# A change to a kernel

A Trainium2 kernel in raw Bass. Each change is traced through the code before it is run; then its result is given, and at the end why.

## The inputs

From the reference program:

~~~python
kernel_name = 'mk_seq_postln_d1_jaxref_r8_20f42c'
_drawn_inputs = setup_inputs
def setup_inputs(seed: int=0):
    np.random.seed(seed)
    _w = jnp.asarray
    def _L0_attn_setup():
        import jax, jax.numpy as jnp
        import numpy as np
        import math
        B, T, E = (1, 256, 128)
        H = 16
        D = E // H
        L = 64
        key = jax.random.key(seed)
        ks = jax.random.split(key, 7)
        s = lambda fan: 1.0 / math.sqrt(fan)
        return {'hidden_states': jax.random.normal(ks[0], (B, T, E), dtype=jnp.float32), 'Wq': jax.random.normal(ks[1], (E, E), dtype=jnp.float32) * s(E), 'Wk_down': jax.random.normal(ks[2], (L, E), dtype=jnp.float32) * s(E), 'Wv_down': jax.random.normal(ks[3], (L, E), dtype=jnp.float32) * s(E), 'q_to_latent': jax.random.normal(ks[4], (H, D, L), dtype=jnp.float32) * s(D), 'v_up': jax.random.normal(ks[5], (H, L, D), dtype=jnp.float32) * s(L), 'Wout': jax.random.normal(ks[6], (E, E), dtype=jnp.float32) * s(E)}
    _L0_attn_in = _L0_attn_setup()
    def _L0_ffn_setup():
        import jax, jax.numpy as jnp
        import numpy as np
        FP8_MAX = 448.0
        SCALE = 1.0
        _FP8_DTYPE = getattr(jnp, 'float8_e4m3fn', jnp.float16)
        def quantize_e4m3(t, scale):
            return jnp.clip(t / scale, -FP8_MAX, FP8_MAX).astype(_FP8_DTYPE)
        key = jax.random.key(seed)
        kx, kw = jax.random.split(key)
        B, N, C, F = (8, 512, 128, 128)
        x = jax.random.normal(kx, (B, N, C), dtype=jnp.float32)
        weight = jax.random.normal(kw, (F, C), dtype=jnp.float32) * 0.02
        bias = jnp.zeros((F,), dtype=jnp.float32)
        return {'x': x, 'weight': weight, 'bias': bias}
    _L0_ffn_in = _L0_ffn_setup()
    _d = {'L0_attn_hidden_states': _L0_attn_in['hidden_states'], 'L0_attn_Wq': _L0_attn_in['Wq'], 'L0_attn_Wk_down': _L0_attn_in['Wk_down'], 'L0_attn_Wv_down': _L0_attn_in['Wv_down'], 'L0_attn_q_to_latent': _L0_attn_in['q_to_latent'], 'L0_attn_v_up': _L0_attn_in['v_up'], 'L0_attn_Wout': _L0_attn_in['Wout'], 'L0_ffn_weight': _L0_ffn_in['weight'], 'L0_ffn_bias': _L0_ffn_in['bias']}
    _x0 = _d['L0_attn_hidden_states']
    _d['L0_attn_hidden_states'] = jax.random.normal(jax.random.fold_in(jax.random.key(seed), 1), (1, 2048, 128), dtype=_x0.dtype)
    del _x0
    return _d
def setup_inputs(seed=0):
    import zlib
    import numpy as np
    out = dict(_drawn_inputs(seed))
    spreads = {'L0_ffn_bias': (0.0, 0.1)}
    factors = {}
    for name, (base, spread) in spreads.items():
        noise = np.random.default_rng([zlib.crc32(name.encode()), seed]).standard_normal(out[name].shape)
        drawn = base * np.exp(spread * noise) if base else spread * noise
        out[name] = jnp.asarray(drawn.astype(out[name].dtype))
    for name, factor in factors.items():
        out[name] = (out[name] * factor).astype(out[name].dtype)
    return out
~~~

## The kernel

This version passes the check below. Parts that the changes do not touch are left out, as marked.

~~~python
import concourse.bass as bass
from concourse import mybir
from contextlib import ExitStack
def postln_block_kernel(nc, x, xT, wqT, wk_down, wv_down, q2lT, v_upT, woutT, ffn_wT, ffn_bias, out):
    f32, bf16, f16 = mybir.dt.float32, mybir.dt.bfloat16, mybir.dt.float16
    fp8 = mybir.dt.float8e4
    ALU, ACT, AX = mybir.AluOpType, mybir.ActivationFunctionType, mybir.AxisListType
    T, E = x.shape
    L = wk_down.shape[0]
    H = 16
    D = E // H
    BT = 128
    NB = T // BT
    CW = 512
    NC = T // CW
    BC = CW // BT
    PARTS = 3
    ROWS = PARTS * PARTS * D
    PAD = 96
    AUG = 128
    VW = 32
    HW = D + 1
    SCALE = 1.0 / 8.0
    EPS = 1e-5
    assert L == 64 and ROWS == 72
    S_TILES = [(i, c, min(CW, (i + 1) * BT - c * CW)) for i in range(NB) for c in range(i // BC + 1)]
    NS = len(S_TILES)
    DIAGONALS = [u for u, (i, c, w) in enumerate(S_TILES) if c == i // BC]
    GROUPS = [[j] for j in range(2 * BC)] + [[8, 9], [10, 11], [12, 13, 14, 15]]
    NG = len(GROUPS)
    def tiles_of(js):
        out = []
        for n, j in enumerate(js):
            c0 = j // BC
            for c in range(c0, NC):
                o = (j - BC * c0) * BT if c == c0 else 0
                out.append((j, c, o, (n * (NC - c0) + c - c0) * CW))
        return out
    TILES = [tiles_of(js) for js in GROUPS]
    FIRST = [sum(len(t) for t in TILES[:n]) for n in range(NG + 1)]
    NT = FIRST[NG]
    LAST_TILES, LAST_ENDS = [], []
    for c in range(NC):
        for j0 in range(0, BC * (c + 1), BC):
            LAST_TILES.append([(j, c, max(j - BC * c, 0) * BT, (j - j0) * CW) for j in range(j0, j0 + BC)])
        LAST_ENDS.append(len(LAST_TILES))
    LAST_NG = len(LAST_TILES)
    LAST_FIRST = [BC * n for n in range(LAST_NG + 1)]
    def layout(last):
        return (LAST_TILES, LAST_FIRST) if last else (TILES, FIRST)
    UNROLL = 3
    S_RING, T_RING, P_RING = 3, 3, 3
    EARLY = 20
    assert NS == NT and H % UNROLL == 1 and sorted(sum(GROUPS, [])) == list(range(NB))
    with ExitStack() as ctx:
        def sb(name, shape, dt=f32):
            return ctx.enter_context(nc.sbuf_tensor(name, shape, dt))
        def sem(name):
            return ctx.enter_context(nc.semaphore(name))
        x_sb = sb("x_sb", [BT, NB, E])
        xT_sb = sb("xT_sb", [E, T])
        wqT_sb = sb("wqT_sb", [E, E])
        wk_sb = sb("wk_sb", [L, E])
        wv_sb = sb("wv_sb", [L, E])
        q2l_sb = sb("q2l_sb", [L, E])
        vup_sb = sb("vup_sb", [L, E])
        wout_sb = sb("wout_sb", [E, E])
        wf_sb = sb("wf_sb", [E, E])
        bias_sb = sb("bias_sb", [BT, E])
        wkh_sb = sb("wkh_sb", [E, E])
        wvh_sb = sb("wvh_sb", [E, E])
        rest = sb("rest", [E, 2, CW])
        q_parts = sb("q_parts", [E, PARTS, T], bf16)
        k_parts = sb("k_parts", [E, PARTS, T], bf16)
        q_aug = sb("q_aug", [AUG, UNROLL, T], bf16)
        k_aug = sb("k_aug", [AUG, UNROLL, T], bf16)
        v_all = sb("v_all", [BT, NB, E])
        v_head = sb("v_head", [BT, UNROLL, NB, VW])
# ... lines 79 to 82 left out
        neg_max = sb("neg_max", [BT, NB])
        max_rest = sb("max_rest", [BT, NB])
        max_parts = sb("max_parts", [BT, PARTS, NB], bf16)
        max_rows = sb("max_rows", [PARTS * NB, BT], bf16)
        recip = sb("recip", [BT, NB, UNROLL])
        sel = sb("sel", [BT, BC, UNROLL * HW])
        ident_f = sb("ident_f", [BT, BT])
        ident_b = sb("ident_b", [BT, BT], bf16)
        mask = sb("mask", [BT, CW])
        masked_scores = sb("masked_scores", [BT, BC, CW])
        w8 = sb("w8", [E, 2, E], fp8)
        w_t = sb("w_t", [E, 4, E])
        w_q = sb("w_q", [E, E], bf16)
        heads_t = sb("heads_t", [E, NC, CW])
        z = sb("z", [BT, NB, E])
        y = sb("y", [BT, NB, E])
        y8 = sb("y8", [BT, NB, E], fp8)
        y_b = sb("y_b", [BT, NB, E], bf16)
        y_t = sb("y_t", [E, NC, CW], bf16)
        f_h = sb("f_h", [BT, NB, E], f16)
        stats = sb("stats", [BT, 2, NB, 6])
        mv = sb("mv", [BT, 2, NB, 2])
        dev = sb("dev", [BT, 2, NB])
        rstd = sb("rstd", [BT, 2, NB])
        shift = sb("shift", [BT, 2, NB])
        root = sb("root", [BT, 3, BC])
        eps = sb("eps", [BT, 1])
        s_bank = [ctx.enter_context(nc.psum_tensor(f"s_bank{n}", [BT, CW], f32)) for n in range(S_RING)]
        t_bank = [ctx.enter_context(nc.psum_tensor(f"t_bank{n}", [BT, CW], f32)) for n in range(T_RING)]
        o_bank = ctx.enter_context(nc.psum_tensor("o_bank", [BT, CW], f32))
        misc = ctx.enter_context(nc.psum_tensor("misc", [BT, CW], f32))
        turned = misc[:, 0:NB * UNROLL * HW].rearrange("p (b r) -> p b r", r=UNROLL * HW)
        max_t = misc[0:PARTS * NB, CW - BT // 2:].bitcast(bf16)
        q_dram = nc.dram_tensor("q_parts_dram", [E, PARTS, T], bf16, kind="Internal").ap()
        k_dram = nc.dram_tensor("k_parts_dram", [E, PARTS, T], bf16, kind="Internal").ap()
        k_weights_loaded = sem("k_weights_loaded")
        q_weights_loaded = sem("q_weights_loaded")
        v_weights_loaded = sem("v_weights_loaded")
        xT_loaded = [sem(f"xT_loaded{c}") for c in range(NC)]
        tail_loaded = sem("tail_loaded")
        constants = sem("constants")
        preset = sem("preset")
        k_folded = sem("k_folded")
        v_folded = sem("v_folded")
        k_folded_sb = sem("k_folded_sb")
        v_folded_sb = sem("v_folded_sb")
        projected = sem("projected")
        first_part = sem("first_part")
        rest_ready = sem("rest_ready")
        second_part = sem("second_part")
        third_part = sem("third_part")
# ... lines 134 to 137 left out
        def head_sems(name):
            return [sem(f"{name}{b}") for b in range(UNROLL)]
# ... lines 140 to 156 left out
        HEAD_SEMS = [cleared, qk_loaded, max_loaded, s_ready, s_reduced, max_ready, max_split, max_turned, max_copied,
# ... lines 158 to 164 left out
        heads_copied = sem("heads_copied")
        attn_ready = sem("attn_ready")
        z_ready = sem("z_ready")
        z_stats = sem("z_stats")
        z_moments = sem("z_moments")
        z_dev = sem("z_dev")
        z_inverted = sem("z_inverted")
        z_shift = sem("z_shift")
        y_ready = sem("y_ready")
        y_rounded = sem("y_rounded")
        yb_ready = sem("yb_ready")
        y_biased = sem("y_biased")
        y_turned = sem("y_turned")
        y_copied = sem("y_copied")
        ffn_ready = sem("ffn_ready")
        ffn_rounded = sem("ffn_rounded")
        r_ready = sem("r_ready")
        r_stats = sem("r_stats")
        r_moments = sem("r_moments")
        r_dev = sem("r_dev")
        r_inverted = sem("r_inverted")
        r_shift = sem("r_shift")
        out_ready = sem("out_ready")
        last_out_ready = sem("last_out_ready")
        weights_ready = sem("weights_ready")
        root_steps = sem("root_steps")
        stored = sem("stored")
        CONSTANTS, PRESETS = 11 + UNROLL, 2
        LOOPS = (H - 2) // UNROLL
        QK_LOADS, MAX_LOADS = 16 * (PARTS + 1), 16
        SPLIT_AFTER, TURN_MAX_AFTER = 7, 9
        block = ctx.enter_context(nc.Block())
        banks = t_bank + [o_bank]
        chunk_bank = s_bank + [o_bank]
        LAST = (H - 1) % UNROLL
        WEIGHT_STEPS = 9
        @block.sync
        def _(sp):
            def load_xT(c):
                cs = slice(c * CW, (c + 1) * CW)
                sp.dma_start(xT_sb[:, cs], xT[:, cs]).then_inc(xT_loaded[c], 16)
            sp.dma_start(wqT_sb[:], wqT).then_inc(q_weights_loaded, 16)
            load_xT(0)
            sp.dma_start(wk_sb[:], wk_down).then_inc(k_weights_loaded, 16)
            sp.dma_start(q2l_sb[:], q2lT).then_inc(k_weights_loaded, 16)
            for c in range(1, NC):
                load_xT(c)
            sp.dma_start(wv_sb[:], wv_down).then_inc(v_weights_loaded, 16)
            sp.dma_start(vup_sb[:], v_upT).then_inc(v_weights_loaded, 16)
            def store_parts(n):
                c, is_k = n // 2, n % 2
                cs = slice(c * CW, (c + 1) * CW)
                dst, src, done = (k_dram, k_parts, k_stored) if is_k else (q_dram, q_parts, q_stored)
                sp.wait_ge(third_part, n + 1)
                sp.dma_start(dst[:, :, cs], src[:, :, cs]).then_inc(done[c], 16)
            def load_head(h, b, cs, done):
                width, size = cs.stop - cs.start, PARTS * D
                k_rows = k_dram[bass.ds(h * D, D), :, cs].rearrange("d j t -> (d j) t").rearrange("(o r) t -> o r t", o=1)
                sp.dma_start(k_aug[0:ROWS, b, cs], k_rows.broadcast_to([PARTS, size, width])).then_inc(done, 16)
                for i in range(PARTS):
                    q_rows = q_dram[bass.ds(h * D, D), i:i + 1, cs]
                    sp.dma_start(q_aug[i * size:(i + 1) * size, b, cs],
                                 q_rows.broadcast_to([D, PARTS, width])).then_inc(done, 16)
            def load_chunk(c):
                sp.wait_ge(q_stored[c], 16)
                sp.wait_ge(k_stored[c], 16)
                load_head(0, 0, slice(c * CW, (c + 1) * CW), chunk_loaded[c])
            def load_max(b):
                sp.wait_ge(max_copied[b], 1)
                sp.dma_start(q_aug[PAD:PAD + PARTS, b, :], max_rows[:]).then_inc(max_loaded[b], 16)
# ... lines 235 to 243 left out
            sp.wait_ge(constants, CONSTANTS)
            load_head(1, 1, slice(0, T), qk_loaded[1])
            load_max(0)
            def step(h, b, more):
                nxt, old = (b + 1) % UNROLL, (b + 2) % UNROLL
                if more:
                    sp.wait_ge(t_exped[b], FIRST[2] + 1)
                    sp.wait_ge(p_used[b], 2)
                    sp.wait_ge(v_ready[nxt], 1)
                    for sems in HEAD_SEMS:
                        sp.sem_clear(sems[old])
                    sp.sem_inc(cleared[b], 1)
                    load_head(h + 2, old, slice(0, T), qk_loaded[old])
                load_max(nxt)
            with sp.Fori(0, (H - 1) // UNROLL - 1) as it:
# ... lines 259 to 262 left out
            for c in range(NC):
                cs = slice(c * CW, (c + 1) * CW)
                if c < NC - 1:
                    sp.wait_ge(out_ready, c + 1)
                else:
                    sp.wait_ge(last_out_ready, 1)
                sp.dma_start(out[cs, :].rearrange("(b p) e -> p b e", p=BT),
                             z[:, c * BC:(c + 1) * BC, :]).then_inc(stored, 16)
            sp.wait_ge(stored, 16 * NC)
        @block.gpsimd
        def _(pool):
# ... lines 274 to 286 left out
            pool.wait_ge(constants, 6)
            pool.memset(eps[:], EPS).then_inc(constants, 1)
            pool.wait_ge(constants, 7)
            pool.memset(q_aug[64:128, 1:UNROLL, :].bitcast(f32), 0.0).then_inc(constants, 1)
# ... lines 291 to 305 left out
            def copy_values(h, b):
                pool.tensor_copy(v_head[:, b, :, b * HW:b * HW + D], v_all[:, :, bass.ds(h * D, D)]).then_inc(v_ready[b], 1)
            def split_max(b, first=False):
                done = max_split[b]
                pool.wait_ge(max_ready[b], 1)
                if not first:
                    pool.wait_ge(max_turned[(b + 2) % UNROLL], 1)
                pool.tensor_copy(max_parts[:, 0, :], neg_max[:]).then_inc(done, 1)
                pool.wait_ge(done, 1)
                pool.tensor_tensor(max_rest[:], neg_max[:], max_parts[:, 0, :], ALU.subtract).then_inc(done, 1)
                pool.wait_ge(done, 2)
                pool.tensor_copy(max_parts[:, 1, :], max_rest[:]).then_inc(done, 1)
                pool.wait_ge(done, 3)
                pool.tensor_tensor(max_parts[:, 2, :], max_rest[:], max_parts[:, 1, :], ALU.subtract).then_inc(done, 1)
            def mask_group(b, n, last=False):
                tiles, start = layout(last)
                for k, (j, c, o, col) in enumerate(tiles[n]):
                    if c == j // BC:
                        pool.wait_ge(t_exped[b], start[n] + k + 1)
                        d = probs[:, (b * NG + n) % P_RING, col + o:col + o + BT]
                        pool.affine_select(out=d, in_=d, compare_op=ALU.is_ge, fill=0.0, base=0,
                                           pattern=[[1, BT]], channel_multiplier=-1).then_inc(masked[b], 1)
            pool.wait_ge(values_copied, NC)
            copy_values(0, 0)
            split_max(0, first=True)
            mask_group(0, 0)
            mask_group(0, 1)
            def step(h, b, last_next=False):
                nxt, old = (b + 1) % UNROLL, (b + 2) % UNROLL
                pool.wait_ge(p_used[old], NG)
                copy_values(h + 1, nxt)
                for n in range(2, NG):
                    mask_group(b, n)
                    if n == SPLIT_AFTER:
                        split_max(nxt)
                mask_group(nxt, 0, last_next)
                mask_group(nxt, 1, last_next)
            with pool.Fori(0, LOOPS) as it:
                for k in range(UNROLL):
                    step(it * UNROLL + k, k)
            for h in range(LOOPS * UNROLL, H - 1):
                step(h, h % UNROLL, h + 2 == H)
            steps = [0]
            def root_step(ins):
                ins.then_inc(root_steps, 1)
                steps[0] += 1
                pool.wait_ge(root_steps, steps[0])
            def invert_deviation(c):
                cs = slice(c * BC, (c + 1) * BC)
                v, a, g = root[:, 0, :], root[:, 1, :], rstd[:, 0, cs]
                pool.wait_ge(z_moments, c + 1)
                root_step(pool.tensor_scalar(v, mv[:, 0, cs, 1], EPS, None, ALU.add))
                root_step(pool.tensor_scalar(g.bitcast(mybir.dt.int32), v.bitcast(mybir.dt.int32), -0.5,
                                             float(0x5F3759DF), ALU.mult, ALU.add))
                for k in range(3):
                    root_step(pool.tensor_tensor(a, g, g, ALU.mult))
                    root_step(pool.tensor_tensor(a, a, v, ALU.mult))
                    root_step(pool.tensor_scalar(a, a, -0.5, 1.5, ALU.mult, ALU.add))
                    ins = pool.tensor_tensor(g, g, a, ALU.mult)
                    if k < 2:
                        root_step(ins)
                ins.then_inc(z_inverted, 1)
            for n in range(2, LAST_NG):
                mask_group(LAST, n, True)
                if n == LAST_ENDS[2] - 1:
                    invert_deviation(0)
            for c in range(NC):
                pool.wait_ge(y_ready, c + 1)
                pool.wait_ge(y_rounded, c + 1)
                for t in range(c * BC, (c + 1) * BC):
                    ins = pool.tensor_tensor(y[:, t, :], y[:, t, :], bias_sb[:], ALU.add)
                ins.then_inc(y_biased, 1)
        @block.scalar
        def _(act):
            def part(n, p):
                c = n // 2
                return (k_parts if n % 2 else q_parts)[:, p, c * CW:(c + 1) * CW]
            def take_first(n):
                act.wait_ge(projected, n + 1)
                act.activation(part(n, 0), banks[n % 4][:], ACT.Copy).then_inc(first_part, 1)
            def take_second(n):
                act.wait_ge(rest_ready, n + 1)
                act.activation(part(n, 1), rest[:, n % 2, :], ACT.Copy).then_inc(second_part, 1)
            take_first(0)
            act.wait_ge(k_folded, 1)
            act.activation(wkh_sb[:], misc[:, 0:E], ACT.Copy, scale=SCALE).then_inc(k_folded_sb, 1)
            take_second(0)
            take_first(1)
            take_second(1)
            for n in range(2, 2 * NC):
                take_first(n)
# ... lines 397 to 405 left out
            def exp_group(b, n, first=False, last=False):
                if n >= P_RING:
                    act.wait_ge(p_used[b], n - P_RING + 1)
                elif not first:
                    act.wait_ge(p_used[(b + 2) % UNROLL], NG + n - P_RING + 1)
                tiles, start = layout(last)
                for k, (j, c, o, col) in enumerate(tiles[n]):
                    u = start[n] + k
                    act.wait_ge(t_ready[b], u + 1)
                    act.activation(probs[:, (b * NG + n) % P_RING, col + o:col + CW],
                                   t_bank[(b * NT + u) % T_RING][:, o:CW], ACT.Exp).then_inc(t_exped[b], 1)
            def copy_max(b, first=False):
                if not first:
                    act.wait_ge(max_loaded[(b + 2) % UNROLL], MAX_LOADS)
                act.wait_ge(max_turned[b], 1)
                act.activation(max_rows[:], max_t, ACT.Copy).then_inc(max_copied[b], 1)
            def copy_sums(b):
                act.wait_ge(p_used[b], NG)
                act.activation(ctx_sb[:], o_bank[:], ACT.Copy).then_inc(o_copied[b], 1)
# ... lines 425 to 427 left out
            def step(b, last_next=False):
                nxt = (b + 1) % UNROLL
                for n in range(2, NG):
                    exp_group(b, n)
                    if n == TURN_MAX_AFTER:
                        copy_max(nxt)
                exp_group(nxt, 0, last=last_next)
                if b == UNROLL - 1:
                    copy_sums(b)
                exp_group(nxt, 1, last=last_next)
            with act.Fori(0, LOOPS) as it:
                for k in range(UNROLL):
                    step(k)
            for h in range(LOOPS * UNROLL, H - 1):
                step(h % UNROLL, h + 2 == H)
            for n in range(1, LAST_NG):
                if n >= 2:
                    exp_group(LAST, n, last=True)
                if n in LAST_ENDS:
                    c = LAST_ENDS.index(n)
                    act.wait_ge(p_used[LAST], n)
                    act.activation(ctx_sb[:, c * BT:(c + 1) * BT], chunk_bank[c][:, 0:BT],
                                   ACT.Copy).then_inc(sums_copied, 1)
            def deviation(c, which, moments, done):
                cs = slice(c * BC, (c + 1) * BC)
                act.wait_ge(moments, c + 1)
                act.activation(dev[:, which, cs], mv[:, which, cs, 1], ACT.Sqrt, bias=eps[:]).then_inc(done, 1)
            def copy_heads(c):
                act.wait_ge(heads_turned, c + 1)
                act.activation(heads_t[:, c, :], chunk_bank[c][:], ACT.Copy).then_inc(heads_copied, 1)
            def copy_y(c):
                act.wait_ge(y_turned, c + 1)
                act.activation(y_t[:, c, :], chunk_bank[c][:, 0:CW // 2].bitcast(bf16), ACT.Copy).then_inc(y_copied, 1)
            def round_ffn(c):
                act.wait_ge(ffn_ready, c + 1)
                act.activation(f_h[:, c * BC:(c + 1) * BC, :].rearrange("p b e -> p (b e)"), chunk_bank[c][:],
                               ACT.Copy).then_inc(ffn_rounded, 1)
            def norm(c, which, src, dst, inverted, shifted, steps, done):
                act.wait_ge(inverted, c + 1)
                act.wait_ge(shifted, steps)
                for t in range(c * BC, (c + 1) * BC):
                    ins = act.activation(dst[:, t, :], src[:, t, :], ACT.Identity, bias=shift[:, which, t:t + 1],
                                         scale=rstd[:, which, t:t + 1])
                ins.then_inc(done, 1)
            def first_norm(c):
                norm(c, 0, z, y, z_inverted, z_shift, c, y_ready)
            def second_norm(c):
                norm(c, 1, y, z, r_inverted, r_shift, c + 1, out_ready)
            def widen_y(c):
                act.wait_ge(y_rounded, c + 1)
                act.activation(y_b[:, c * BC:(c + 1) * BC, :], y8[:, c * BC:(c + 1) * BC, :],
                               ACT.Copy).then_inc(yb_ready, 1)
            deviation(1, 0, z_moments, z_dev)
            copy_y(0)
            first_norm(1)
            copy_heads(3)
            round_ffn(0)
            deviation(2, 0, z_moments, z_dev)
            widen_y(1)
            copy_y(1)
            first_norm(2)
            round_ffn(1)
            deviation(0, 1, r_moments, r_dev)
            widen_y(2)
            copy_y(2)
            deviation(3, 0, z_moments, z_dev)
            round_ffn(2)
            first_norm(3)
            deviation(1, 1, r_moments, r_dev)
            widen_y(3)
            copy_y(3)
            second_norm(0)
            round_ffn(3)
            deviation(2, 1, r_moments, r_dev)
            second_norm(1)
            deviation(3, 1, r_moments, r_dev)
            second_norm(2)
        @block.tensor
        def _(pe):
            pe.wait_ge(q_weights_loaded, 16)
# ... lines 508 to 521 left out
            def project_values(i):
                c, t = i // BC, i * BT
                if i == 0:
                    pe.wait_ge(v_folded_sb, 1)
                pe.wait_ge(rest_ready, NC + c + 1)
                mm = pe.matmul(banks[c][:, t - c * CW:t - c * CW + BT], xT_sb[:, t:t + BT], wvh_sb[:],
                               start=True, stop=True)
                if i % BC == BC - 1:
                    mm.then_inc(projected, 1)
            def max_tile(b, u, first=False):
                i, c, w = S_TILES[u]
                bank = s_bank[(b * NS + u) % S_RING]
                if u >= S_RING:
                    pe.wait_ge(s_reduced[b], u - S_RING + 1)
                elif not first:
                    pe.wait_ge(s_reduced[(b + 2) % UNROLL], NS + u - S_RING + 1)
                pe.matmul(bank[:, 0:w], q_aug[0:PAD, b, i * BT:(i + 1) * BT],
                          k_aug[0:PAD, b, c * CW:c * CW + w], start=True, stop=True).then_inc(s_ready[b], 1)
            def score_tile(b, n, k, first=False, last=False):
                tiles, start = layout(last)
                j, c, o, col = tiles[n][k]
                u = start[n] + k
                if u >= T_RING:
                    pe.wait_ge(t_exped[b], u - T_RING + 1)
                elif not first:
                    pe.wait_ge(t_exped[(b + 2) % UNROLL], NT + u - T_RING + 1)
                pe.matmul(t_bank[(b * NT + u) % T_RING][:, o:CW], k_aug[:, b, j * BT:(j + 1) * BT],
                          q_aug[:, b, c * CW + o:(c + 1) * CW], start=True, stop=True).then_inc(t_ready[b], 1)
            def score_group(b, n, max_tiles, first=False, last=False):
                for k in range(len(layout(last)[0][n])):
                    score_tile(b, n, k, first, last)
                    if max_tiles:
                        max_tile(*max_tiles.pop(0))
# ... lines 555 to 571 left out
            def turn_sums(b):
                pe.wait_ge(o_copied[b], 1)
                for c in range(NC):
                    mm = pe.matmul(turned[:, c * BC:(c + 1) * BC, :].rearrange("p b r -> p (b r)"),
                                   ctx_sb[:, c * BT:(c + 1) * BT], sel[:].rearrange("p b r -> p (b r)"),
                                   start=True, stop=True)
                mm.then_inc(ctx_turned[b], 1)
            def turn_max(b):
                pe.wait_ge(max_split[b], 4)
                pe.transpose(max_t, max_parts[:].rearrange("p a b -> p (a b)"), ident_b[:]).then_inc(max_turned[b], 1)
# ... lines 582 to 587 left out
            pe.wait_ge(qk_loaded[1], QK_LOADS)
            early = [(1, u) for u in range(EARLY)]
            for _ in range(6):
                max_tile(*early.pop(0))
# ... lines 592 to 598 left out
            def step(b, more2):
                nxt, old = (b + 1) % UNROLL, (b + 2) % UNROLL
                tiles = [(nxt, u) for u in range(EARLY, NS)]
                tiles += [(old, u) for u in range(EARLY)] if more2 else []
                pe.wait_ge(v_ready[b], 1)
                for n in range(NG):
                    if n == 1 and b == 0:
                        pe.wait_ge(normalised[old], 1)
                    value_group(b, n)
                    if n + 2 < NG:
                        if n + 2 == SPLIT_AFTER and more2:
                            pe.wait_ge(cleared[b], 1)
                        if n + 2 == SPLIT_AFTER + 1 and more2:
                            pe.wait_ge(qk_loaded[old], QK_LOADS)
                        score_group(b, n + 2, tiles)
                        if n + 2 == TURN_MAX_AFTER:
                            turn_max(nxt)
                    else:
                        if n + 2 == NG:
                            pe.wait_ge(max_loaded[nxt], MAX_LOADS)
                        score_group(nxt, n + 2 - NG, tiles, last=not more2)
                assert not tiles
                if b == UNROLL - 1:
                    pe.wait_ge(max_copied[nxt], 1)
                    turn_sums(b)
# ... lines 624 to 628 left out
            def last_value_part(n, part):
                if part == 0:
                    pe.wait_ge(t_exped[LAST], LAST_FIRST[n + 1])
                half = len(LAST_TILES[n]) // 2
                for j, c, o, col in LAST_TILES[n][part * half:(part + 1) * half]:
                    if c == j // BC:
                        pe.wait_ge(masked[LAST], j + 1)
                    for q in range(o // BT, BC):
                        p0 = col + q * BT
                        mm = pe.matmul(chunk_bank[c][q * VW:(q + 1) * VW, 0:BT], v_head[:, LAST, j, :],
                                       probs[:, (LAST * NG + n) % P_RING, p0:p0 + BT],
                                       start=j == 0, stop=j == BC * c + q)
                if part == 1:
                    mm.then_inc(p_used[LAST], 1)
            def turn_last_sums(c):
                pe.wait_ge(sums_copied, c + 1)
                pe.matmul(chunk_bank[c][:, 0:BC * HW].rearrange("p (b r) -> p b r", r=HW),
                          ctx_sb[:, c * BT:(c + 1) * BT], sel[:, :, 0:HW], start=True, stop=True).then_inc(sums_turned, 1)
            def turn_heads(c):
                pe.wait_ge(heads_ready, c + 1)
                for b in range(BC):
                    mm = pe.transpose(chunk_bank[c][:, b * BT:(b + 1) * BT], heads[:, c * BC + b, :], ident_f[:])
                mm.then_inc(heads_turned, 1)
            def project_out(c, blocks=range(BC)):
                pe.wait_ge(heads_copied, c + 1)
                for b in blocks:
                    mm = pe.matmul(chunk_bank[c][:, b * BT:(b + 1) * BT], heads_t[:, c, b * BT:(b + 1) * BT],
                                   wout_sb[:], start=True, stop=True)
                if b == BC - 1:
                    mm.then_inc(attn_ready, 1)
            def turn_y(c):
                pe.wait_ge(yb_ready, c + 1)
                for b in range(BC):
                    mm = pe.transpose(chunk_bank[c][:, b * BT // 2:(b + 1) * BT // 2].bitcast(bf16),
                                      y_b[:, c * BC + b, :], ident_b[:])
                mm.then_inc(y_turned, 1)
            def linear(c):
                pe.wait_ge(y_copied, c + 1)
                for b in range(BC):
                    mm = pe.matmul(chunk_bank[c][:, b * BT:(b + 1) * BT], y_t[:, c, b * BT:(b + 1) * BT],
                                   w_q[:], start=True, stop=True)
                mm.then_inc(ffn_ready, 1)
            pe.wait_ge(tail_loaded, 64)
            pe.wait_ge(v_ready[LAST], 1)
            for n in range(LAST_NG):
                if n == LAST_NG - 1:
                    pe.wait_ge(weights_ready, WEIGHT_STEPS)
                    turn_y(0)
                last_value_part(n, 0)
                for k in range(BC):
                    if k == BC // 2:
                        last_value_part(n, 1)
                    if n + 2 < LAST_NG:
                        score_tile(LAST, n + 2, k, last=True)
                    for c, end in enumerate(LAST_ENDS[:-1]):
                        if n == end and k == 1:
                            turn_last_sums(c)
                        if n == end + 1 and k == 1:
                            turn_heads(c)
                        if n == end + 2 and k % 2 and c < 2:
                            project_out(c, range(k - 1, k + 1))
            project_out(2)
            turn_last_sums(3)
            turn_heads(3)
            linear(0)
            project_out(3)
            turn_y(1)
            linear(1)
            turn_y(2)
            linear(2)
            turn_y(3)
            linear(3)
        @block.vector
        def _(dve):
            last = UNROLL - 1
            dve.memset(tile_max[:], -3.0e38).then_inc(p_used[last], NG)
            dve.memset(rstd[:, 0, :], 0.0).then_inc(o_copied[last], 1)
            dve.memset(recip[:], 0.0).then_inc(normalised[last], 1)
            dve.memset(q_aug[64:128, 0, :].bitcast(f32), 0.0).then_inc(preset, 1)
            dve.memset(k_aug[64:96, 0, :].bitcast(f32), 0.0).then_inc(preset, 1)
            dve.wait_ge(constants, 2)
            dve.tensor_copy(sel[:], ident_f[:].rearrange("p (q r) -> p q r", q=BC)[:, :, 0:UNROLL * HW]).then_inc(preset, 1)
            def part(n, p):
                c = n // 2
                return (k_parts if n % 2 else q_parts)[:, p, c * CW:(c + 1) * CW]
            def subtract_first(n):
                dve.wait_ge(first_part, n + 1)
                if n >= 2:
                    dve.wait_ge(third_part, n - 1)
                dve.tensor_tensor(rest[:, n % 2, :], banks[n % 4][:], part(n, 0), ALU.subtract).then_inc(rest_ready, 1)
            def subtract_second(n):
                dve.wait_ge(second_part, n + 1)
                dve.tensor_tensor(part(n, 2), rest[:, n % 2, :], part(n, 1), ALU.subtract).then_inc(third_part, 1)
            for n in range(2):
                subtract_first(n)
# ... lines 724 to 729 left out
            def reduce_tile(b, u):
                i, c, w = S_TILES[u]
                dve.wait_ge(s_ready[b], u + 1)
                scores, top = s_bank[(b * NS + u) % S_RING][:, 0:w], tile_max[:, b, i, c:c + 1]
                if c == i // BC:
                    if i >= BC:
                        dve.wait_ge(s_reduced[b], DIAGONALS[i - BC] + 1)
                    ins = dve.tensor_tensor_reduce(masked_scores[:, i % BC, 0:w], scores, mask[:, CW - w:], 1.0, -3.0e38,
                                                   ALU.add, ALU.max, top)
                else:
                    ins = dve.tensor_reduce(top, scores, AX.X, ALU.max)
                ins.then_inc(s_reduced[b], 1)
            def negate_max(b):
                dve.wait_ge(s_reduced[b], NS)
                dve.tensor_reduce(neg_max[:], tile_max[:, b], AX.X, ALU.max, negate=True).then_inc(max_ready[b], 1)
            def normalise(h, b):
                sums = turned.rearrange("p b (k r) -> p b k r", r=HW)
                out_heads = heads[:].rearrange("p b (h d) -> p b h d", d=D)[:, :, bass.ds(h - (UNROLL - 1), UNROLL), :]
                dve.wait_ge(ctx_turned[b], 1)
                dve.reciprocal(recip[:], sums[:, :, :, D]).then_inc(recip_ready, 1)
                dve.wait_ge(recip_ready, 1)
                dve.sem_clear(recip_ready)
                dve.tensor_tensor(out_heads, sums[:, :, :, 0:D],
                                  recip[:].rearrange("p b (k o) -> p b k o", o=1).broadcast_to([BT, NB, UNROLL, D]),
                                  ALU.mult).then_inc(normalised[b], 1)
            dve.wait_ge(constants, 5)
            for u in range(NS):
                reduce_tile(0, u)
            negate_max(0)
            for u in range(EARLY):
                reduce_tile(1, u)
            def step(h, b, more2):
                nxt, old = (b + 1) % UNROLL, (b + 2) % UNROLL
                for u in range(EARLY, NS):
                    reduce_tile(nxt, u)
                negate_max(nxt)
                if more2:
                    for u in range(EARLY):
                        reduce_tile(old, u)
                if b == UNROLL - 1:
                    normalise(h, b)
# ... lines 771 to 775 left out
            count = [0]
            def weight_step(ins):
                ins.then_inc(weights_ready, 1)
                count[0] += 1
                dve.wait_ge(weights_ready, count[0])
            dve.wait_ge(tail_loaded, 64)
            weight_step(dve.tensor_scalar(w_t[:, 0, :], wf_sb[:], 448.0, -448.0, ALU.min, ALU.max))
            weight_step(dve.tensor_scalar(w_t[:, 1, :], wf_sb[:], 240.0, -240.0, ALU.min, ALU.max))
            weight_step(dve.tensor_scalar(w8[:, 0, :], w_t[:, 1, :], 1.0, None, ALU.mult, saturate=False))
            weight_step(dve.tensor_scalar(w8[:, 1, :], w_t[:, 0, :], 0.5, None, ALU.mult, saturate=False))
            weight_step(dve.tensor_tensor(w_t[:, 2, :], w_t[:, 0, :], w_t[:, 0, :], ALU.mult))
            weight_step(dve.tensor_scalar(w_t[:, 2, :], w_t[:, 2, :], 128.0 ** 2, None, ALU.is_ge))
            weight_step(dve.scalar_tensor_tensor(out=w_t[:, 3, :], in0=w8[:, 1, :], scalar=2.0, in1=w8[:, 0, :],
                                                 op0=ALU.mult, op1=ALU.subtract))
            weight_step(dve.tensor_tensor(w_t[:, 1, :], w_t[:, 3, :], w_t[:, 2, :], ALU.mult))
            weight_step(dve.tensor_tensor(w_q[:], w_t[:, 1, :], w8[:, 0, :], ALU.add))
            assert count[0] == WEIGHT_STEPS
            def chunk(tensor, c):
                return tensor[:, c * BC:(c + 1) * BC]
            def flat(tensor, c):
                return chunk(tensor, c).rearrange("p b e -> p (b e)")
            def copy_last_sums(c):
                dve.wait_ge(p_used[LAST], LAST_ENDS[c])
                dve.tensor_copy(ctx_sb[:, c * BT:(c + 1) * BT], chunk_bank[c][:, 0:BT]).then_inc(sums_copied, 1)
            def normalise_last(c):
                sums = chunk_bank[c][:, 0:BC * HW].rearrange("p (b d) -> p b d", d=HW)
                inverse = chunk(recip, c)[:, :, 0:1]
                dve.wait_ge(sums_turned, c + 1)
                dve.reciprocal(inverse, sums[:, :, D:HW]).then_inc(sums_inverted, 1)
                dve.wait_ge(sums_inverted, c + 1)
                dve.tensor_tensor(chunk(heads, c)[:, :, E - D:], sums[:, :, 0:D],
                                  inverse.broadcast_to([BT, BC, D]), ALU.mult).then_inc(heads_ready, 1)
            def copy_heads(c):
                dve.wait_ge(heads_turned, c + 1)
                dve.tensor_copy(heads_t[:, c, :], chunk_bank[c][:]).then_inc(heads_copied, 1)
            def moments(c, which, src, stats_done, done):
                for t in range(c * BC, (c + 1) * BC):
                    dve.bn_stats(stats[:, which, t, :], src[:, t, :]).then_inc(stats_done, 1)
                for t in range(c * BC, (c + 1) * BC):
                    dve.wait_ge(stats_done, t + 1)
                    ins = dve.bn_aggr(mv[:, which, t, :], stats[:, which, t, :])
                ins.then_inc(done, 1)
            def residual(c):
                dve.wait_ge(attn_ready, c + 1)
                dve.tensor_tensor(flat(z, c), chunk_bank[c][:], flat(x_sb, c), ALU.add).then_inc(z_ready, 1)
                dve.wait_ge(z_ready, c + 1)
                moments(c, 0, z, z_stats, z_moments)
            def first_norm(c):
                dve.wait_ge(z_inverted, c + 1)
                dve.wait_ge(z_moments, c + 1)
                for t in range(c * BC, (c + 1) * BC):
                    ins = dve.tensor_scalar(y[:, t, :], z[:, t, :], mv[:, 0, t, 0:1], rstd[:, 0, t:t + 1],
                                            ALU.subtract, ALU.mult)
                ins.then_inc(y_ready, 1)
                round_y(c)
                dve.wait_ge(y_rounded, c + 1)
                dve.tensor_copy(chunk(y_b, c), chunk(y8, c)).then_inc(yb_ready, 1)
            def round_y(c):
                dve.wait_ge(y_ready, c + 1)
                dve.tensor_copy(chunk(y8, c), chunk(y, c), saturate=False).then_inc(y_rounded, 1)
            def second_residual(c):
                dve.wait_ge(y_biased, c + 1)
                dve.wait_ge(ffn_rounded, c + 1)
                dve.tensor_tensor(chunk(y, c), chunk(y, c), chunk(f_h, c), ALU.add).then_inc(r_ready, 1)
                dve.wait_ge(r_ready, c + 1)
                moments(c, 1, y, r_stats, r_moments)
            def scale_shift(c, which, moments_done, dev_ready, steps, inverted, shifted):
                rs = chunk(rstd[:, which], c)
                dve.wait_ge(dev_ready, steps)
                dve.reciprocal(rs, chunk(dev[:, which], c)).then_inc(inverted, 1)
                dve.wait_ge(inverted, c + 1)
                dve.wait_ge(moments_done, c + 1)
                dve.scalar_tensor_tensor(out=chunk(shift[:, which], c), in0=chunk(mv[:, which], c)[:, :, 0],
                                         scalar=-1.0, in1=rs, op0=ALU.mult, op1=ALU.mult).then_inc(shifted, 1)
            def last_norm(c):
                dve.wait_ge(r_dev, c + 1)
                dve.reciprocal(chunk(rstd[:, 1], c), chunk(dev[:, 1], c)).then_inc(r_inverted, 1)
                dve.wait_ge(r_inverted, c + 1)
                dve.wait_ge(r_moments, c + 1)
                for t in range(c * BC, (c + 1) * BC):
                    ins = dve.tensor_scalar(z[:, t, :], y[:, t, :], mv[:, 1, t, 0:1], rstd[:, 1, t:t + 1],
                                            ALU.subtract, ALU.mult)
                ins.then_inc(last_out_ready, 1)
            def first_scale(c):
                scale_shift(c, 0, z_moments, z_dev, c, z_inverted, z_shift)
            def second_scale(c):
                scale_shift(c, 1, r_moments, r_dev, c + 1, r_inverted, r_shift)
            normalise_last(0)
            copy_heads(0)
            normalise_last(1)
            residual(0)
            copy_heads(1)
            residual(1)
            normalise_last(2)
            first_norm(0)
            copy_heads(2)
            copy_last_sums(3)
            first_scale(1)
            normalise_last(3)
            residual(2)
            round_y(1)
            first_scale(2)
            second_residual(0)
            round_y(2)
            residual(3)
            second_scale(0)
            first_scale(3)
            second_residual(1)
            round_y(3)
            second_residual(2)
            second_scale(1)
            second_residual(3)
            second_scale(2)
            last_norm(3)
_INS = ["x", "xT", "wqT", "wk_down", "wv_down", "q2lT", "v_upT", "woutT", "ffn_wT", "ffn_bias"]
def kernel(L0_attn_hidden_states, L0_attn_Wq, L0_attn_Wk_down, L0_attn_Wv_down, L0_attn_q_to_latent,
           L0_attn_v_up, L0_attn_Wout, L0_ffn_weight, L0_ffn_bias):
    import numpy as np
    import concourse.bacc as bacc
    from concourse import mybir as _mybir
    from concourse.bass_utils import run_bass_kernel_spmd
    x = np.asarray(L0_attn_hidden_states)[0]
    T, E = x.shape
    H, D, L = L0_attn_q_to_latent.shape
    laid = {
# ... lines 901 to 913 left out
    for name in _INS:
        a = np.ascontiguousarray(laid[name])
        arrays[f"in_{name}"] = a
        args.append(nc.dram_tensor(f"in_{name}", a.shape, _mybir.dt.from_np(a.dtype), kind="ExternalInput").ap())
    out = nc.dram_tensor("out", (T, E), _mybir.dt.from_np(x.dtype), kind="ExternalOutput").ap()
# ... lines 919 to 922 left out
~~~

## The check

Each version is built for the chip and then run in the instruction-level simulator with its race detector on. The run must end, and the outputs must be finite and agree with the reference within bounds. A version can fail by a data race, a semaphore race, a deadlock, NaN or inf, wrong values, a read of memory that it has not written, or a refusal by the build. The simulator fills memory that was never written with NaN and refuses most reads of bytes that still belong to an earlier tile.

## Change 1, to the kernel above

~~~diff
--- before.py
+++ after.py
@@ -50,7 +50,7 @@
         return (LAST_TILES, LAST_FIRST) if last else (TILES, FIRST)
     UNROLL = 3
     S_RING, T_RING, P_RING = 3, 3, 3
-    EARLY = 20
+    EARLY = 21
     assert NS == NT and H % UNROLL == 1 and sorted(sum(GROUPS, [])) == list(range(NB))
     with ExitStack() as ctx:
         def sb(name, shape, dt=f32):
~~~

### Trace

1. The diff has one hunk: `EARLY = 20` becomes `EARLY = 21`. It touches the tensor queue (`early`, and `tiles` in `step`), the vector queue (both `range(EARLY)` loops and `range(EARLY, NS)`), and through them `s_bank`, `q_aug`, `k_aug`, `s_ready` and `s_reduced`. No shape or allocation changes.

2. Counts. `S_TILES` holds 4·(1+2+3+4) = 40, so NS = 40. Groups 0..10 hold 4,4,4,4,3,3,3,3,4,4,4 tiles, so NT = 40 and NG = 11. FIRST is 0,4,8,12,16,19,22,25,28,32,36,40. The assert `NS == NT` is unaffected.

3. Does the pop list still balance? In `step` with `more2`, `tiles` holds 40−21 = 19 entries of `nxt` plus 21 of `old`, which is 40. Score groups 2..10 and then 0, 1 pop 32 + 8 = 40. Without `more2` there are 19 entries, all popped, and `if max_tiles:` covers the rest. `assert not tiles` holds on both paths.

4. Do the vector and tensor queues still agree? The vector step reduces (nxt, 21..39), then `negate_max(nxt)`, then (old, 0..20). The tensor queue issues the same sequence. Its prologue pops six of `early`; the lines that drain the rest are left out, so nothing is claimed for them.

5. Ring of banks: can the moved tile deadlock? Tile (old, 0) has u = 0 < S_RING, so it executes `pe.wait_ge(s_reduced[(b + 2) % UNROLL], NS + u - S_RING + 1)`, with `max_tile`'s b being old. That is `s_reduced[nxt] >= 38`, met when nxt tile 37 is reduced. That tile was issued earlier, so the wait closes.

6. Are the semaphore clears still ordered? SP clears `sems[old]` and then does `sp.sem_inc(cleared[b], 1)`. The tensor queue waits `cleared[b]` when `n + 2 == SPLIT_AFTER`, i.e. at the start of group 7. Groups 2..6 pop 4+4+3+3+3 = 17 entries, so group 7 pops numbers 18, 19 and 20. The first old tile cannot precede pop 20, so its `s_ready[old]` increment follows the clear. The vector queue reaches old tiles only after `negate_max(nxt)` needs `s_reduced[nxt]` at 40, hence nxt tile 39, pop 19, also after the clear. No semaphore race here.

7. Is the operand load ordered with the moved tile? With 20, pops 1..20 were nxt 20..39, and group 8 began with (old, 0). With 21, pops 1..19 are nxt 21..39, and pop 20, the last of group 7, is (old, 0). The load wait is `if n + 2 == SPLIT_AFTER + 1 and more2: pe.wait_ge(qk_loaded[old], QK_LOADS)`, executed before group 8. So exactly one old tile precedes it.

8. Bytes in the first trip, h = 0, b = 0: old = 2. SP issues `load_head(h + 2, old, slice(0, T), qk_loaded[old])` after the `cleared[0]` increment, writing `k_aug[0:72, 2, 0:2048]` and `q_aug[0:24]`, `[24:48]`, `[48:72]` of slot 2 by four DMAs, 64 increments. Pop 20 executes `pe.matmul(bank[:, 0:w], q_aug[0:PAD, 2, 0:128], k_aug[0:PAD, 2, 0:128], ...)`, reading rows 0..71 of both.

9. Could another wait cover it? Before pop 20 the tensor queue waits `cleared[b]`, `t_exped`, `s_reduced[nxt]`, `v_ready[b]`; `value_group` is partly left out. `cleared[b]` is incremented before these DMAs are even issued. The printed exps and reductions concern heads b and nxt, whose progress needs no `qk_loaded[old]`. The Trainium skill's DMA page states that only the full completion count tells that data has landed. Nothing printed orders the read after the writes.

10. Does it recur? Each step with `more2` has the same pop 20, so a middle trip (b = 1, old = 0) reads slot 0 beside the DMAs overwriting it with head h+2. The last step has no old tiles and is clean.

11. Weighing. Counts, banks and clears close; the read of `q_aug`/`k_aug` slot old against `load_head` does not. On some schedules the first read could meet unwritten rows, but SP starts the load once `t_exped[b]` reaches 9, well before group 7, so the data may have landed; the missing order holds on every schedule. A data race is forecast.

Verdict before the run: it fails with a data race (chance of passing: 4 in 100).

### Result

The version failed with a data race.

~~~text
RaceCondition: Single-core race (core 0)
READ(k_aug) without proper synchronization with prior op WRITE(k_aug) that updates qk_loaded2 to 16, but this READ only waited on qk_loaded2 >= 0. The prior op is SDMA packets on HWDGE queue of SP (qSPDynamicHW) engines 0,1,2 (#38 on engine 0).
Prior Instruction I-146 :  SP DMACopy out=[dt.bfloat16@k_aug_set+4096:[[6144, 72], [1, 1], [1, 2048]], R64[SP_bcreg0_lo:SP_bcreg0_hi]] in=[dt.bfloat16@k_parts_dram_set:R[SP_tmp_144][[0, 3], [2048, 24], [1, 2048]], R64[SP_bcreg0_lo:SP_bcreg0_hi]] queue=qSPDynamicHW mode=Copy oob_is_err=True cce_op=AluOpType.bypass single_packet=False ant_dge_precooked=False  update:S[qk_loaded2]+=16
Current Instruction I-1848 :  PE Matmult wait:S[s_reduced1]>=38 out=[dt.float32@s_bank2_set:[[512, 128], [1, 128]]] in=[dt.bfloat16@k_aug_set+4096:[[6144, 96], [1, 128]], dt.bfloat16@q_aug_set+4096:[[6144, 96], [1, 128]]] start_tensor_calc=True stop_tensor_calc=True tile_size=(128, 128) tile_position=(0, 0)  update:S[s_ready2]++1
~~~

## Trying a fix

Steps 7 and 8 already found this. The message's `k_aug` read is tile (2, 0): it waits `s_reduced1` >= 38 and writes `s_bank2`. The write updates `qk_loaded2` to 16, one of four loads totalling 64. The load wait must precede group 7, after the `cleared[b]` wait.

~~~diff
--- before.py
+++ after.py
@@ -609,5 +609,5 @@
                         if n + 2 == SPLIT_AFTER and more2:
                             pe.wait_ge(cleared[b], 1)
-                        if n + 2 == SPLIT_AFTER + 1 and more2:
+                        if n + 2 == SPLIT_AFTER and more2:
                             pe.wait_ge(qk_loaded[old], QK_LOADS)
                         score_group(b, n + 2, tiles)
~~~

The full wait for 64 now precedes pops 18 to 20 and so orders all four loads before (old, 0), in every slot. It stands after the `cleared[b]` wait, so it cannot pass on a stale count. A deadlock is unlikely: SP issues the loads right after that increment, and they need nothing from group 7. The remaining risk is in the left-out prologue, which must drain 21 early tiles instead of 20. Chance of passing: 92 in 100.

The patched version passed the check.

The pass confirms that the moved wait orders slot old's loads before (old, 0), with `EARLY = 21` kept; the patched version was not run on a chip. It cures the fault. "The load wait must precede group 7" is too strong: it need only precede pop 20. As placed, it also holds back group 7's score tiles and nxt tiles 38 and 39, which a wait just before (old, 0) would not.

## Why change 1 failed

By the Trainium skill's DMA page, only the full completion count shows that data has landed, so the wait for `QK_LOADS` has to stand before the first tile of slot old. Before the change, 20 entries of nxt filled groups 2 to 7 exactly, and the first old tile opened group 8, behind the wait. Without that order a chip could multiply stale or partly written rows (not run).

The trace in hindsight. The forecast of a data race was right, and steps 7 and 8 decided it. Step 8's "reading rows 0..71 of both" is short: the matmul reads `0:PAD`, rows 0..95, of which the DMAs of `load_head` write rows 0..71.

Step 11's "SP starts the load once `t_exped[b]` reaches 9" omits `sp.wait_ge(p_used[b], 2)` and `sp.wait_ge(v_ready[nxt], 1)`. Its "well before group 7" is not supported either: SP issues the loads after the `cleared[b]` increment that group 7 waits for, and nothing printed makes it issue them before group 7 starts.

Step 9 calls `value_group` partly left out; its whole definition is left out and only its call is printed. Its list of waits also omits `pe.wait_ge(normalised[old], 1)`, which runs when b is 0 and does not order these loads either. The failing run settles that doubt: nothing in it ordered this read.

Step 4 left the prologue's drain of `early` open. The patched version passed with 21 early tiles, so the left-out lines cope with that count.

To carry over. When a change moves how many work items are issued ahead in an interleaved list, recount which item falls just before each wait placed by group number, and check that no item of the next buffer slot comes ahead of the wait for that slot's DMA loads.
